# A change to a kernel

A Trainium2 kernel in Tile for eight cores. Each change is traced through the code before it is run; then its result is given, and at the end why.

## The inputs

From the reference program:

~~~python
kernel_name = 'mk_xattn_ffn_d1_seqx_r4_fa5268'
~~~

The reference program's inputs, by name, type and shape, before any split over the cores:

~~~text
x: bfloat16 [16, 512, 256]
ctx_768: bfloat16 [16, 1601, 192]
L0_xattn_Wq: bfloat16 [256, 256]
L0_xattn_Wk: bfloat16 [192, 256]
L0_xattn_Wv: bfloat16 [192, 256]
L0_xattn_Wo: bfloat16 [256, 256]
L0_xattn_bo: bfloat16 [256]
L0_ffn_w_gate: bfloat16 [704, 256]
L0_ffn_w_up: bfloat16 [704, 256]
L0_ffn_w_down: bfloat16 [256, 704]
~~~

## The kernel

This version passes the check below.

~~~python
from concourse import mybir
import concourse.bass as bass
from concourse.masks import make_identity
A = mybir.AluOpType
AF = mybir.ActivationFunctionType
AX = mybir.AxisListType
F32 = mybir.dt.float32
BF = mybir.dt.bfloat16
I32 = mybir.dt.int32
PSUM = bass.MemoryType.PSUM
B = 2
N = 512
M = 1601
NCH = 13
MT = 65
D = 256
C = 192
FF = 704
def input_shard_spec():
    core = ("core_a", "core_b", "hbm")
    return {"x": (core, None, None), "ctx_768": (core, None, None)}
class Kern:
    def __init__(self, tc, ins, outs):
        self.tc, self.nc, self.ins, self.out = tc, tc.nc, ins, outs[0]
    def quant(self, src, P, F, dst, pre, pool_tt):
        nc, w = self.nc, self.work
        nb = F // 16
        blk = lambda ap: ap.rearrange("p (b k) -> p b k", k=16)
        bc = lambda ap: ap.unsqueeze(2).to_broadcast([P, nb, 16])
        tt = nc.gpsimd.tensor_tensor if pool_tt else nc.vector.tensor_tensor
        am = w.tile([P, nb], F32, name="q_am", tag="q_am")
        sc = w.tile([P, nb], F32, name="q_sc", tag="q_sc")
        r = w.tile([P, nb], F32, name="q_r", tag="q_r")
        v = w.tile([P, F], F32, name="q_v", tag="q_v")
        e = w.tile([P, F], I32, name="q_e", tag="q_e", bufs=1)
        m = w.tile([P, F], BF, name="q_m", tag="q_m")
        t = w.tile([P, F], BF, name="q_t", tag="q_t")
        q = w.tile([P, F], BF, name="q_q", tag="q_q")
        nc.vector.tensor_reduce(out=am[:], in_=blk(src), axis=AX.X, op=A.max, apply_absolute_value=True)
        nc.vector.tensor_scalar(out=sc[:], in0=am[:], scalar1=pre / 6.0, scalar2=1e-12, op0=A.mult, op1=A.max)
        nc.vector.reciprocal(out=r[:], in_=sc[:])
        nc.vector.tensor_scalar(out=r[:], in0=r[:], scalar1=pre * (1.0 - 2.0 ** -20), scalar2=None, op0=A.mult)
        tt(out=blk(v[:]), in0=blk(src), in1=bc(r[:]), op=A.mult)
        nc.vector.tensor_scalar(out=e[:], in0=v[:].bitcast(I32), scalar1=0x7F800000, scalar2=None, op0=A.bitwise_and)
        nc.vector.tensor_scalar(out=m[:], in0=e[:].bitcast(F32), scalar1=1.0, scalar2=96.0, op0=A.max, op1=A.mult)
        tt(out=t[:], in0=v[:], in1=m[:], op=A.add)
        tt(out=q[:], in0=t[:], in1=m[:], op=A.subtract)
        tt(out=blk(dst), in0=blk(q[:]), in1=bc(sc[:]), op=A.mult)
    def consts(self):
        nc, k = self.nc, self.keep
        self.ident_b = k.tile([128, 128], BF, name="ident_b")
        self.ident_f = k.tile([128, 128], F32, name="ident_f")
        make_identity(nc, self.ident_b[:])
        make_identity(nc, self.ident_f[:])
        self.mhalf = k.tile([128, 4], F32, name="mhalf")
        nc.gpsimd.memset(self.mhalf[:], -0.5)
    def load(self):
        nc, k, ins = self.nc, self.keep, self.ins
        self.xs, self.cs = [], []
        for b in range(B):
            self.xs.append(k.tile([128, 4, D], BF, name=f"xs{b}"))
            self.cs.append(k.tile([128, NCH, C], BF, name=f"cs{b}"))
        self.wq_r = k.tile([128, 2, D], BF, name="wq_r")
        self.wk_r = k.tile([128, 2, D], BF, name="wk_r")
        self.wv = k.tile([128, 2, D], BF, name="wv")
        self.wo = k.tile([128, 2, D], BF, name="wo")
        self.bo = k.tile([128, D], BF, name="bo")
        def ld_x(b, eng):
            eng.dma_start(out=self.xs[b][:], in_=ins["x"][b].rearrange("(t p) d -> p t d", p=128))
        def ld_c(b, eng, eng2):
            src = ins["ctx_768"][b][0:1536].rearrange("(p c) k -> p c k", c=12)
            for i, e in ((0, eng), (1, eng2)):
                e.dma_start(out=self.cs[b][:, 6 * i:6 * i + 6, :], in_=src[:, 6 * i:6 * i + 6, :])
            eng2.dma_start(out=self.cs[b][0:MT, 12, :], in_=ins["ctx_768"][b][1536:M])
        ld_x(0, nc.sync)
        ld_c(0, nc.scalar, nc.sync)
        nc.scalar.dma_start(out=self.wk_r[:, 0, :], in_=ins["L0_xattn_Wk"][0:128])
        nc.scalar.dma_start(out=self.wk_r[0:64, 1, :], in_=ins["L0_xattn_Wk"][128:C])
        nc.sync.dma_start(out=self.wq_r[:], in_=ins["L0_xattn_Wq"][:, :].rearrange("(k p) e -> p k e", p=128))
        nc.scalar.dma_start(out=self.wv[:, 0, :], in_=ins["L0_xattn_Wv"][0:128])
        nc.scalar.dma_start(out=self.wv[0:64, 1, :], in_=ins["L0_xattn_Wv"][128:C])
        ld_x(1, nc.sync)
        ld_c(1, nc.sync, nc.sync)
        nc.sync.dma_start(out=self.wo[:], in_=ins["L0_xattn_Wo"][:, :].rearrange("(k p) e -> p k e", p=128))
        nc.sync.dma_start(out=self.bo[:], in_=ins["L0_xattn_bo"][:].unsqueeze(0).to_broadcast([128, D]))
        self.wg_r = k.tile([128, 6, D], BF, name="wg_r")
        self.wu_r = k.tile([128, 6, D], BF, name="wu_r")
        self.wd_r = k.tile([128, 2, FF], BF, name="wd_r")
        for t, nm in ((self.wg_r, "L0_ffn_w_gate"), (self.wu_r, "L0_ffn_w_up")):
            nc.sync.dma_start(out=t[:, 0:5, :], in_=ins[nm][0:640].rearrange("(i p) k -> p i k", p=128))
            nc.sync.dma_start(out=t[0:64, 5, :], in_=ins[nm][640:FF])
        nc.sync.dma_start(out=self.wd_r[:], in_=ins["L0_ffn_w_down"][:, :].rearrange("(i p) k -> p i k", p=128))
    def pads(self):
        nc, k = self.nc, self.keep
        self.wq = k.tile([128, 2, 16, 32], BF, name="wq")
        self.wk = k.tile([128, 2, 16, 32], BF, name="wk")
        nc.vector.memset(self.wk[:], 0.0)
        nc.vector.memset(self.wq[:], 0.0)
        nc.vector.tensor_copy(out=self.wk[:, 0, :, 0:16], in_=self.wk_r[:, 0, :].rearrange("p (h d) -> p h d", d=16))
        nc.vector.tensor_copy(out=self.wk[0:64, 1, :, 0:16], in_=self.wk_r[0:64, 1, :].rearrange("p (h d) -> p h d", d=16))
        for i in range(2):
            nc.vector.tensor_scalar(out=self.wq[:, i, :, 0:16], in0=self.wq_r[:, i, :].rearrange("p (h d) -> p h d", d=16),
                                    scalar1=0.25, scalar2=None, op0=A.mult)
        self.va = [k.tile([128, NCH, 16, 32], BF, name=f"va{b}") for b in range(B)]
        for b in range(B):
            nc.gpsimd.memset(self.va[b][:], 0.0)
            nc.gpsimd.memset(self.va[b][:, :, :, 16:17], 1.0)
    def ln(self, src, P, T, dst, tag):
        nc, w = self.nc, self.work
        st = w.tile([128, T, 6], F32, name="ln_st" + tag, tag="ln_st" + tag)
        mv = w.tile([128, T, 2], F32, name="ln_mv" + tag, tag="ln_mv" + tag)
        rs = w.tile([128, T], F32, name="ln_rs" + tag, tag="ln_rs" + tag)
        for t in range(T):
            nc.vector.bn_stats(out=st[:, t, :], in_=src(t))
        for t in range(T):
            nc.vector.bn_aggr(out=mv[:, t, :], in_=st[:, t, :])
        nc.vector.tensor_scalar(out=rs[:], in0=mv[:, :, 1], scalar1=1e-5, scalar2=None, op0=A.add)
        nc.gpsimd.tensor_tensor(out=rs[:], in0=rs[:], in1=self.mhalf[:, 0:T], op=A.pow)
        for t in range(T):
            nc.vector.tensor_scalar(out=dst(t), in0=src(t), scalar1=mv[:, t, 0:1], scalar2=rs[:, t:t + 1],
                                    op0=A.subtract, op1=A.mult)
    def evict(self, out, in_, i):
        if i % 2 and self.startup:
            self.nc.scalar.copy(out=out, in_=in_)
        else:
            self.nc.vector.tensor_copy(out=out, in_=in_)
    def ps_m(self, shape, dt):
        return self.psm.tile(shape, dt, name="pm", tag="m")
    def ps_big(self, shape, dt):
        return self.pss.tile(shape, dt, name="psb", tag="s")
    def prep(self, b):
        nc, k, w = self.nc, self.keep, self.work
        self.startup = b == 0
        xn = w.tile([128, 4, D], BF, name="xn", tag="xn", bufs=1)
        xT = w.tile([128, 2, N], BF, name="xT", tag="xT", bufs=1)
        self.ln(lambda t: self.xs[b][:, t, :], 128, 4, lambda t: xn[:, t, :], "1")
        cT0 = w.tile([128, M], BF, name="cT0", tag="cT0", bufs=1)
        cT1 = w.tile([64, M], BF, name="cT1", tag="cT1", bufs=1)
        n = 0
        for part, (dst, w0, pw) in enumerate(((cT0, 0, 128), (cT1, 128, 64))):
            for c0 in range(0, NCH, 8):
                cc = list(range(c0, min(NCH, c0 + 8)))
                ps = self.ps_m([128, 1024], BF)
                tot = 0
                for c in cc:
                    mm = 128 if c < 12 else MT
                    nc.tensor.transpose(ps[0:pw, (c - c0) * 128:(c - c0) * 128 + mm], self.cs[b][0:mm, c, w0:w0 + pw],
                                        self.ident_b[0:mm, 0:mm])
                    tot += mm
                self.evict(dst[0:pw, c0 * 128:c0 * 128 + tot], ps[0:pw, 0:tot], n)
                n += 1
        for kk in range(2):
            ps = self.ps_m([128, 1024], BF)
            for t in range(4):
                nc.tensor.transpose(ps[:, t * 128:(t + 1) * 128], xn[:, t, kk * 128:(kk + 1) * 128], self.ident_b[:])
            self.evict(xT[:, kk, :], ps[:, 0:N], n)
            n += 1
        self.kT[b], self.qT[b] = [], []
        for g in range(4):
            kt = k.tile([128, NCH * 128], BF, name=f"kT{b}{g}")
            nc.gpsimd.memset(kt[:, M:NCH * 128], 0.0)
            qt = k.tile([128, N], BF, name=f"qT{b}{g}")
            self.kT[b].append(kt)
            self.qT[b].append(qt)
            ps = self.ps_m([128, N], F32)
            for kk in range(2):
                nc.tensor.matmul(ps[:], lhsT=self.wq[:, kk, 4 * g:4 * g + 4, :], rhs=xT[:, kk, :], start=kk == 0, stop=kk == 1)
            self.evict(qt[:], ps[:], n)
            n += 1
            for m0 in range(0, M, 512):
                mm = min(512, M - m0)
                ps = self.ps_m([128, 512], F32)
                nc.tensor.matmul(ps[:, 0:mm], lhsT=self.wk[:, 0, 4 * g:4 * g + 4, :], rhs=cT0[:, m0:m0 + mm], start=True, stop=False)
                nc.tensor.matmul(ps[:, 0:mm], lhsT=self.wk[0:64, 1, 4 * g:4 * g + 4, :], rhs=cT1[:, m0:m0 + mm], start=False, stop=True)
                self.evict(kt[:, m0:m0 + mm], ps[:, 0:mm], n)
                n += 1
            if g == 0:
                for c in range(NCH):
                    mm = 128 if c < 12 else MT
                    ps = self.ps_m([128, 512], F32)
                    nc.tensor.matmul(ps[0:mm, 0:D], lhsT=cT0[:, c * 128:c * 128 + mm], rhs=self.wv[:, 0, :], start=True, stop=False)
                    nc.tensor.matmul(ps[0:mm, 0:D], lhsT=cT1[:, c * 128:c * 128 + mm], rhs=self.wv[0:64, 1, :], start=False, stop=True)
                    self.evict(self.va[b][0:mm, c, :, 0:16], ps[0:mm, 0:D].rearrange("p (h d) -> p h d", d=16), n)
                    n += 1
    def attn(self, b, after_group):
        nc, w = self.nc, self.work
        blocks = [(g, c, j) for g in range(4) for c in range(NCH) for j in range(4)]
        o = {}
        for u0 in range(0, len(blocks), 3):
            bl = blocks[u0:u0 + 3]
            s = self.pss.tile([128, 1536], F32, name="s", tag="s")
            p = self.pp.tile([128, 1536], BF, name="p", tag="p")
            for i, (g, c, j) in enumerate(bl):
                r = slice(32 * j, 32 * j + 32)
                nc.tensor.matmul(s[:, i * 512:(i + 1) * 512], lhsT=self.kT[b][g][r, c * 128:c * 128 + 128],
                                 rhs=self.qT[b][g][r, :], start=True, stop=True)
            pr = 128 if any(c < 12 for _, c, _ in bl) else MT
            nc.scalar.activation(out=p[0:pr, 0:512 * len(bl)], in_=s[0:pr, 0:512 * len(bl)], func=AF.Exp)
            done = []
            for i, (g, c, j) in enumerate(bl):
                mm = 128 if c < 12 else MT
                if g not in o:
                    o[g] = self.pso.tile([128, 512], F32, name="o", tag="o")
                nc.tensor.matmul(o[g][32 * j:32 * j + 32, :], lhsT=self.va[b][0:mm, c, 4 * g + j, :],
                                 rhs=p[0:mm, i * 512:(i + 1) * 512], start=c == 0, stop=c == NCH - 1)
                if c == NCH - 1 and j == 3:
                    done.append(g)
            for g in done:
                self.norm(b, g, o[g])
                after_group(g)
    def norm(self, b, g, o):
        nc, w = self.nc, self.work
        os = w.tile([128, 512], F32, name="os", tag="os", bufs=1)
        nc.vector.tensor_copy(out=os[:], in_=o[:])
        ps = self.ps_m([128, 512], F32)
        for t in range(4):
            nc.tensor.transpose(ps[:, t * 128:(t + 1) * 128], os[:, t * 128:(t + 1) * 128], self.ident_f[:])
        v = ps[:].rearrange("p (t h e) -> p t h e", t=4, h=4)
        rc = w.tile([128, 4, 4], F32, name="rc", tag="rc")
        nc.vector.reciprocal(out=rc[:], in_=v[:, :, :, 16])
        for t in range(4):
            nc.vector.tensor_tensor(out=self.on[b][:, t, 64 * g:64 * g + 64].rearrange("p (h d) -> p h d", d=16), in0=v[:, t, :, 0:16],
                                    in1=rc[:, t, :].unsqueeze(2).to_broadcast([128, 4, 16]), op=A.mult)
    def weights(self):
        nc, k, w = self.nc, self.keep, self.work
        self.wgT = k.tile([128, 2, FF], BF, name="wgT")
        self.wuT = k.tile([128, 2, FF], BF, name="wuT")
        self.wdT = k.tile([128, 6, D], BF, name="wdT")
        for src, dst in ((self.wg_r, self.wgT), (self.wu_r, self.wuT)):
            wq = src
            for i0, ni, P in ((0, 2, 128), (2, 2, 128), (4, 1, 128), (5, 1, 64)):
                self.quant(src[0:P, i0:i0 + ni, :].rearrange("p i k -> p (i k)"), P, ni * D,
                           wq[0:P, i0:i0 + ni, :].rearrange("p i k -> p (i k)"), 1.0, True)
            for kk in range(2):
                ps = self.ps_m([128, 1024], BF)
                for i in range(6):
                    P = 128 if i < 5 else 64
                    nc.tensor.transpose(ps[:, i * 128:i * 128 + P], wq[0:P, i, kk * 128:(kk + 1) * 128], self.ident_b[0:P, 0:P])
                nc.vector.tensor_copy(out=dst[:, kk, :], in_=ps[:, 0:FF])
        wq = self.wd_r
        for i in range(2):
            self.quant(self.wd_r[:, i, :], 128, FF, wq[:, i, :], 1.0, True)
        for c0, nch in ((0, 4), (4, 2)):
            ps = self.ps_m([128, 1024], BF)
            for c in range(c0, c0 + nch):
                P = 128 if c < 5 else 64
                for i in range(2):
                    nc.tensor.transpose(ps[0:P, (c - c0) * 256 + i * 128:(c - c0) * 256 + i * 128 + 128], wq[:, i, c * 128:c * 128 + P],
                                        self.ident_b[:])
            for c in range(c0, c0 + nch):
                P = 128 if c < 5 else 64
                nc.vector.tensor_copy(out=self.wdT[0:P, c, :], in_=ps[0:P, (c - c0) * 256:(c - c0) * 256 + 256])
    def ffn(self, b, t):
        nc, w = self.nc, self.work
        psb = self.ps_m([128, 1024], BF)
        for kk in range(2):
            nc.tensor.transpose(psb[:, kk * 128:(kk + 1) * 128], self.on[b][:, t, kk * 128:(kk + 1) * 128], self.ident_b[:])
        oT = w.tile([128, 2, 128], BF, name="oT", tag="oT")
        nc.vector.tensor_copy(out=oT[:].rearrange("p k n -> p (k n)"), in_=psb[:, 0:256])
        xb = w.tile([128, D], F32, name="xb", tag="xb")
        nc.gpsimd.tensor_tensor(out=xb[:], in0=self.xs[b][:, t, :], in1=self.bo[:], op=A.add)
        ps = self.ps_m([128, 512], F32)
        for kk in range(2):
            nc.tensor.matmul(ps[:, 0:D], lhsT=oT[:, kk, :], rhs=self.wo[:, kk, :], start=kk == 0, stop=kk == 1)
        x1 = w.tile([128, D], F32, name="x1", tag="x1")
        nc.vector.tensor_tensor(out=x1[:], in0=ps[:, 0:D], in1=xb[:], op=A.add)
        h0 = w.tile([128, D], F32, name="h0", tag="h0")
        self.ln(lambda _: x1[:], 128, 1, lambda _: h0[:], "2")
        hq = w.tile([128, D], BF, name="hq", tag="hq")
        self.quant(h0[:], 128, D, hq[:], 1.0, False)
        psb = self.ps_m([128, 1024], BF)
        for kk in range(2):
            nc.tensor.transpose(psb[:, kk * 128:(kk + 1) * 128], hq[:, kk * 128:(kk + 1) * 128], self.ident_b[:])
        hT = w.tile([128, 2, 128], BF, name="hT", tag="hT")
        nc.vector.tensor_copy(out=hT[:].rearrange("p k n -> p (k n)"), in_=psb[:, 0:256])
        h2 = w.tile([128, FF], F32, name="h2", tag="h2")
        for f0 in range(0, FF, 256):
            fw = min(256, FF - f0)
            ps = self.ps_m([128, 512], F32)
            for o0, wT in ((0, self.wgT), (256, self.wuT)):
                for kk in range(2):
                    nc.tensor.matmul(ps[:, o0:o0 + fw], lhsT=hT[:, kk, :], rhs=wT[:, kk, f0:f0 + fw], start=kk == 0, stop=kk == 1)
            th = w.tile([128, 256], F32, name="th", tag="th")
            nc.scalar.activation(out=th[:, 0:fw], in_=ps[:, 0:fw], func=AF.Tanh, scale=0.5)
            w1 = w.tile([128, 256], F32, name="w1", tag="w1")
            nc.vector.scalar_tensor_tensor(out=w1[:, 0:fw], in0=th[:, 0:fw], scalar=1.0, in1=ps[:, 0:fw], op0=A.add, op1=A.mult)
            nc.vector.tensor_tensor(out=h2[:, f0:f0 + fw], in0=w1[:, 0:fw], in1=ps[:, 256:256 + fw], op=A.mult)
        gq = w.tile([128, FF], BF, name="gq", tag="gq")
        self.quant(h2[:], 128, FF, gq[:], 0.5, False)
        psb = self.ps_m([128, 1024], BF)
        gT = w.tile([128, 6, 128], BF, name="gT", tag="gT", bufs=1)
        for i in range(6):
            P = 128 if i < 5 else 64
            nc.tensor.transpose(psb[0:P, i * 128:(i + 1) * 128], gq[:, i * 128:i * 128 + P], self.ident_b[:])
        nc.vector.tensor_copy(out=gT[:, 0:5, :].rearrange("p i n -> p (i n)"), in_=psb[:, 0:640])
        nc.vector.tensor_copy(out=gT[0:64, 5, :], in_=psb[0:64, 640:768])
        ps = self.ps_m([128, 512], F32)
        for i in range(6):
            P = 128 if i < 5 else 64
            nc.tensor.matmul(ps[:, 0:D], lhsT=gT[0:P, i, :], rhs=self.wdT[0:P, i, :], start=i == 0, stop=i == 5)
        nc.vector.tensor_tensor(out=self.mine[b][:, t, :], in0=ps[:, 0:D], in1=x1[:], op=A.add)
    def gather(self, b):
        nc, tc = self.nc, self.tc
        mine, every = self.mine[b], self.every[b]
        with tc.collective(replica_groups=[list(range(8))], shared_outs=[every[:]], sems=1) as cc:
            (recv,) = cc.sems
            cc.remote_dma_broadcast_einops(every[:], mine[:].rearrange("p t d -> p (t d)"), remote_sem=recv, repeat="R p f -> S p R f")
            cc.wait_inc(recv, 16, acquire=[every[:]])
        ov = self.out[:, :, :].rearrange("(r b) (t p) d -> b p r t d", b=B, p=128)[b]
        ev = every[:].rearrange("p r (t d) -> p r t d", t=4)
        for r in range(8):
            (nc.sync if r % 2 else nc.scalar).dma_start(out=ov[:, r], in_=ev[:, r])
    def run(self):
        tc = self.tc
        with (
            tc.tile_pool(name="keep", bufs=1) as self.keep,
            tc.tile_pool(name="work", bufs=2) as self.work,
            tc.tile_pool(name="pp", bufs=3) as self.pp,
            tc.tile_pool(name="pss", bufs=2, space=PSUM) as self.pss,
            tc.tile_pool(name="pso", bufs=1, space=PSUM) as self.pso,
            tc.tile_pool(name="psm", bufs=1, space=PSUM) as self.psm,
        ):
            k = self.keep
            self.kT, self.qT = {}, {}
            self.mine = [k.tile([128, 4, D], BF, name=f"mine{b}") for b in range(B)]
            self.on = [k.tile([128, 4, D], BF, name=f"on{b}") for b in range(B)]
            self.every = [k.tile([128, 8, 4 * D], BF, name=f"every{b}") for b in range(B)]
            self.load()
            self.consts()
            self.pads()
            self.prep(0)
            self.startup = False
            def ag0(g):
                if g == 0:
                    self.prep(1)
                if g == 1:
                    self.weights()
            def ag1(g):
                self.ffn(0, g)
            self.attn(0, ag0)
            self.attn(1, ag1)
            self.gather(0)
            for t in range(4):
                self.ffn(1, t)
            self.gather(1)
def kernel(tc, ins, outs):
    Kern(tc, ins, outs).run()
~~~

## The check

Each version is built for the chip and then run in the instruction-level simulator with its race detector on. The run must end, and the outputs must be finite and agree with the reference within bounds. A version can fail by a data race, a semaphore race, a deadlock, NaN or inf, wrong values, a read of memory that it has not written, or a refusal by the build. The simulator fills memory that was never written with NaN and refuses most reads of bytes that still belong to an earlier tile. Tile gives a tile its slot at its first write; tiles of one tag take their slots in the order in which the code first writes them, while other ready work may be reordered; a deadlock over slots is found when the kernel is built. The race detector takes semaphore waits and drains, with what follows from them, as order. Queue order serves between TensorE's matmuls and transposes, except in the row-tile case below; on another engine it does not order a compute instruction's write after an earlier compute instruction's read, whatever the distance. It also counts as data races, when nothing orders them, two engines on one PSUM bank and 32-partition quadrant, reads included; two matmuls from different row tiles of one tiling mode into one bank and quadrant; and two Pool instructions in which different Q7 cores both read or both write the same 16 partitions, the cores being counted from each operand's start partition. A wait on an engine's compute instruction covers its earlier compute instructions. Most reads of SBUF or PSUM bytes last written under another tensor's name are refused, padding included.

## Change 1, to the kernel above

~~~diff
--- before.py
+++ after.py
@@ -101,9 +101,8 @@
         for i in range(2):
             nc.vector.tensor_scalar(out=self.wq[:, i, :, 0:16], in0=self.wq_r[:, i, :].rearrange("p (h d) -> p h d", d=16),
                                     scalar1=0.25, scalar2=None, op0=A.mult)
-        self.va = [k.tile([128, NCH, 16, 32], BF, name=f"va{b}") for b in range(B)]
+        self.va = [k.tile([128, NCH, 16, 17], BF, name=f"va{b}") for b in range(B)]
         for b in range(B):
-            nc.gpsimd.memset(self.va[b][:], 0.0)
             nc.gpsimd.memset(self.va[b][:, :, :, 16:17], 1.0)
     def ln(self, src, P, T, dst, tag):
         nc, w = self.nc, self.work
@@ -119,137 +118,168 @@
         for t in range(T):
             nc.vector.tensor_scalar(out=dst(t), in0=src(t), scalar1=mv[:, t, 0:1], scalar2=rs[:, t:t + 1],
                                     op0=A.subtract, op1=A.mult)
-    def evict(self, out, in_, i):
-        if i % 2 and self.startup:
+    def evict(self, out, in_):
+        self.ev += 1
+        if self.ev % 2 and self.startup:
             self.nc.scalar.copy(out=out, in_=in_)
         else:
             self.nc.vector.tensor_copy(out=out, in_=in_)
     def ps_m(self, shape, dt):
-        return self.psm.tile(shape, dt, name="pm", tag="m")
-    def ps_big(self, shape, dt):
-        return self.pss.tile(shape, dt, name="psb", tag="s")
-    def prep(self, b):
-        nc, k, w = self.nc, self.keep, self.work
-        self.startup = b == 0
-        xn = w.tile([128, 4, D], BF, name="xn", tag="xn", bufs=1)
-        xT = w.tile([128, 2, N], BF, name="xT", tag="xT", bufs=1)
-        self.ln(lambda t: self.xs[b][:, t, :], 128, 4, lambda t: xn[:, t, :], "1")
-        cT0 = w.tile([128, M], BF, name="cT0", tag="cT0", bufs=1)
-        cT1 = w.tile([64, M], BF, name="cT1", tag="cT1", bufs=1)
-        n = 0
+        return self.psm_cur.tile(shape, dt, name="pm", tag="m")
+    def ctx_T(self, b):
+        nc, k = self.nc, self.keep
+        cT0, cT1 = self.cT[b] = (self.work.tile([128, M], BF, name="cT0", tag="cT0", bufs=1),
+                                 self.work.tile([64, M], BF, name="cT1", tag="cT1", bufs=1))
         for part, (dst, w0, pw) in enumerate(((cT0, 0, 128), (cT1, 128, 64))):
             for c0 in range(0, NCH, 8):
-                cc = list(range(c0, min(NCH, c0 + 8)))
                 ps = self.ps_m([128, 1024], BF)
                 tot = 0
-                for c in cc:
+                for c in range(c0, min(NCH, c0 + 8)):
                     mm = 128 if c < 12 else MT
                     nc.tensor.transpose(ps[0:pw, (c - c0) * 128:(c - c0) * 128 + mm], self.cs[b][0:mm, c, w0:w0 + pw],
                                         self.ident_b[0:mm, 0:mm])
                     tot += mm
-                self.evict(dst[0:pw, c0 * 128:c0 * 128 + tot], ps[0:pw, 0:tot], n)
-                n += 1
+                self.evict(dst[0:pw, c0 * 128:c0 * 128 + tot], ps[0:pw, 0:tot])
+                yield
+    def x_T(self, b):
+        nc, w = self.nc, self.work
+        xn = w.tile([128, 4, D], BF, name="xn", tag="xn", bufs=1)
+        self.xT[b] = w.tile([128, 2, N], BF, name="xT", tag="xT", bufs=1)
+        self.ln(lambda t: self.xs[b][:, t, :], 128, 4, lambda t: xn[:, t, :], "1")
+        yield
+        ps = self.ps_m([128, 1024], BF)
         for kk in range(2):
-            ps = self.ps_m([128, 1024], BF)
             for t in range(4):
-                nc.tensor.transpose(ps[:, t * 128:(t + 1) * 128], xn[:, t, kk * 128:(kk + 1) * 128], self.ident_b[:])
-            self.evict(xT[:, kk, :], ps[:, 0:N], n)
-            n += 1
-        self.kT[b], self.qT[b] = [], []
-        for g in range(4):
-            kt = k.tile([128, NCH * 128], BF, name=f"kT{b}{g}")
-            nc.gpsimd.memset(kt[:, M:NCH * 128], 0.0)
-            qt = k.tile([128, N], BF, name=f"qT{b}{g}")
-            self.kT[b].append(kt)
-            self.qT[b].append(qt)
-            ps = self.ps_m([128, N], F32)
-            for kk in range(2):
-                nc.tensor.matmul(ps[:], lhsT=self.wq[:, kk, 4 * g:4 * g + 4, :], rhs=xT[:, kk, :], start=kk == 0, stop=kk == 1)
-            self.evict(qt[:], ps[:], n)
-            n += 1
-            for m0 in range(0, M, 512):
-                mm = min(512, M - m0)
-                ps = self.ps_m([128, 512], F32)
-                nc.tensor.matmul(ps[:, 0:mm], lhsT=self.wk[:, 0, 4 * g:4 * g + 4, :], rhs=cT0[:, m0:m0 + mm], start=True, stop=False)
-                nc.tensor.matmul(ps[:, 0:mm], lhsT=self.wk[0:64, 1, 4 * g:4 * g + 4, :], rhs=cT1[:, m0:m0 + mm], start=False, stop=True)
-                self.evict(kt[:, m0:m0 + mm], ps[:, 0:mm], n)
-                n += 1
-            if g == 0:
-                for c in range(NCH):
-                    mm = 128 if c < 12 else MT
-                    ps = self.ps_m([128, 512], F32)
-                    nc.tensor.matmul(ps[0:mm, 0:D], lhsT=cT0[:, c * 128:c * 128 + mm], rhs=self.wv[:, 0, :], start=True, stop=False)
-                    nc.tensor.matmul(ps[0:mm, 0:D], lhsT=cT1[:, c * 128:c * 128 + mm], rhs=self.wv[0:64, 1, :], start=False, stop=True)
-                    self.evict(self.va[b][0:mm, c, :, 0:16], ps[0:mm, 0:D].rearrange("p (h d) -> p h d", d=16), n)
-                    n += 1
-    def attn(self, b, after_group):
-        nc, w = self.nc, self.work
-        blocks = [(g, c, j) for g in range(4) for c in range(NCH) for j in range(4)]
-        o = {}
-        for u0 in range(0, len(blocks), 3):
-            bl = blocks[u0:u0 + 3]
-            s = self.pss.tile([128, 1536], F32, name="s", tag="s")
-            p = self.pp.tile([128, 1536], BF, name="p", tag="p")
-            for i, (g, c, j) in enumerate(bl):
-                r = slice(32 * j, 32 * j + 32)
-                nc.tensor.matmul(s[:, i * 512:(i + 1) * 512], lhsT=self.kT[b][g][r, c * 128:c * 128 + 128],
-                                 rhs=self.qT[b][g][r, :], start=True, stop=True)
-            pr = 128 if any(c < 12 for _, c, _ in bl) else MT
-            nc.scalar.activation(out=p[0:pr, 0:512 * len(bl)], in_=s[0:pr, 0:512 * len(bl)], func=AF.Exp)
-            done = []
-            for i, (g, c, j) in enumerate(bl):
+                nc.tensor.transpose(ps[:, kk * 512 + t * 128:kk * 512 + (t + 1) * 128], xn[:, t, kk * 128:(kk + 1) * 128], self.ident_b[:])
+        self.evict(self.xT[b][:].rearrange("p k n -> p (k n)"), ps[:])
+        yield
+    def qk(self, b, g):
+        nc, k = self.nc, self.keep
+        cT0, cT1 = self.cT[b]
+        xT = self.xT[b]
+        kt = self.kT[b][g] = k.tile([128, NCH * 128], BF, name=f"kT{b}{g}")
+        qt = self.qT[b][g] = k.tile([128, N], BF, name=f"qT{b}{g}")
+        nc.gpsimd.memset(kt[:, M:NCH * 128], 0.0)
+        for m0 in range(0, M, 512):
+            mm = min(512, M - m0)
+            ps = self.ps_m([128, 512], F32)
+            nc.tensor.matmul(ps[:, 0:mm], lhsT=self.wk[:, 0, 4 * g:4 * g + 4, :], rhs=cT0[:, m0:m0 + mm], start=True, stop=False)
+            nc.tensor.matmul(ps[:, 0:mm], lhsT=self.wk[0:64, 1, 4 * g:4 * g + 4, :], rhs=cT1[:, m0:m0 + mm], start=False, stop=True)
+            self.evict(kt[:, m0:m0 + mm], ps[:, 0:mm])
+            yield
+        ps = self.ps_m([128, N], F32)
+        for kk in range(2):
+            nc.tensor.matmul(ps[:], lhsT=self.wq[:, kk, 4 * g:4 * g + 4, :], rhs=xT[:, kk, :], start=kk == 0, stop=kk == 1)
+        self.evict(qt[:], ps[:])
+        yield
+    def vproj(self, b):
+        nc = self.nc
+        cT0, cT1 = self.cT[b]
+        for c0 in range(0, NCH, 2):
+            nc2 = min(2, NCH - c0)
+            ps = self.ps_m([128, 512], F32)
+            for c in range(c0, c0 + nc2):
                 mm = 128 if c < 12 else MT
-                if g not in o:
-                    o[g] = self.pso.tile([128, 512], F32, name="o", tag="o")
-                nc.tensor.matmul(o[g][32 * j:32 * j + 32, :], lhsT=self.va[b][0:mm, c, 4 * g + j, :],
-                                 rhs=p[0:mm, i * 512:(i + 1) * 512], start=c == 0, stop=c == NCH - 1)
-                if c == NCH - 1 and j == 3:
-                    done.append(g)
-            for g in done:
-                self.norm(b, g, o[g])
-                after_group(g)
-    def norm(self, b, g, o):
-        nc, w = self.nc, self.work
-        os = w.tile([128, 512], F32, name="os", tag="os", bufs=1)
-        nc.vector.tensor_copy(out=os[:], in_=o[:])
+                o = (c - c0) * D
+                nc.tensor.matmul(ps[0:mm, o:o + D], lhsT=cT0[:, c * 128:c * 128 + mm], rhs=self.wv[:, 0, :], start=True, stop=False)
+                nc.tensor.matmul(ps[0:mm, o:o + D], lhsT=cT1[:, c * 128:c * 128 + mm], rhs=self.wv[0:64, 1, :], start=False, stop=True)
+            mm = 128 if c0 < 12 else MT
+            self.evict(self.va[b][0:mm, c0:c0 + nc2, :, 0:16].rearrange("p c h d -> p (c h) d"),
+                       ps[0:mm, 0:D * nc2].rearrange("p (h d) -> p h d", d=16))
+            yield
+    def phase(self, b, n0, W):
+        per = 512 // W
+        for sg in range(4 // per):
+            pairs = [(sg * per + gl, c) for c in range(NCH) for gl in range(per)]
+            for i in range(NCH):
+                for j in range(4):
+                    yield dict(b=b, n0=n0, W=W, j=j, pairs=pairs[i * per:(i + 1) * per], first=i == 0, last=i == NCH - 1, sg=sg)
+    def scores(self, un):
+        nc = self.nc
+        s = self.pss.tile([128, 1536], F32, name="s", tag="s")
+        for i, bk in enumerate(un):
+            r = slice(32 * bk["j"], 32 * bk["j"] + 32)
+            W = bk["W"]
+            for q, (g, c) in enumerate(bk["pairs"]):
+                nc.tensor.matmul(s[:, i * 512 + q * W:i * 512 + (q + 1) * W], lhsT=self.kT[bk["b"]][g][r, c * 128:c * 128 + 128],
+                                 rhs=self.qT[bk["b"]][g][r, bk["n0"]:bk["n0"] + W], start=True, stop=True)
+        return s
+    def exp(self, un, s):
+        p = self.pp.tile([128, 1536], BF, name="p", tag="p")
+        self.nc.scalar.activation(out=p[:, 0:512 * len(un)], in_=s[:, 0:512 * len(un)], func=AF.Exp)
+        return p
+    def av(self, un, p):
+        nc = self.nc
+        done = None
+        for i, bk in enumerate(un):
+            W, j, b = bk["W"], bk["j"], bk["b"]
+            per = 512 // W
+            for q, (g, c) in enumerate(bk["pairs"]):
+                mm = 128 if c < 12 else MT
+                gl = g % per
+                nc.tensor.matmul(self.o[32 * j:32 * j + 17, gl * W:(gl + 1) * W], lhsT=self.va[b][0:mm, c, 4 * g + j, :],
+                                 rhs=p[0:mm, i * 512 + q * W:i * 512 + (q + 1) * W], start=bk["first"] and q == 0, stop=c == NCH - 1,
+                                 skip_group_check=True)
+            if bk["last"] and j == 3:
+                done = bk
+                self.norm_a(bk)
+        return done
+    def norm_a(self, bk):
+        bk["os"] = os = self.work.tile([128, 512], F32, name="os", tag="os")
+        self.nc.vector.tensor_copy(out=os[:], in_=self.o[:])
+    def norm_b(self, bk):
+        nc, w, os = self.nc, self.work, bk["os"]
+        b, W, sg = bk["b"], bk["W"], bk["sg"]
         ps = self.ps_m([128, 512], F32)
         for t in range(4):
             nc.tensor.transpose(ps[:, t * 128:(t + 1) * 128], os[:, t * 128:(t + 1) * 128], self.ident_f[:])
         v = ps[:].rearrange("p (t h e) -> p t h e", t=4, h=4)
         rc = w.tile([128, 4, 4], F32, name="rc", tag="rc")
         nc.vector.reciprocal(out=rc[:], in_=v[:, :, :, 16])
-        for t in range(4):
-            nc.vector.tensor_tensor(out=self.on[b][:, t, 64 * g:64 * g + 64].rearrange("p (h d) -> p h d", d=16), in0=v[:, t, :, 0:16],
-                                    in1=rc[:, t, :].unsqueeze(2).to_broadcast([128, 4, 16]), op=A.mult)
-    def weights(self):
-        nc, k, w = self.nc, self.keep, self.work
+        nt = W // 128
+        per = 512 // W
+        for gl in range(per):
+            g = sg * per + gl
+            t0 = bk["n0"] // 128
+            for tl in range(nt):
+                i = gl * nt + tl
+                nc.vector.tensor_tensor(out=self.on[b][:, t0 + tl, 64 * g:64 * g + 64].rearrange("p (h d) -> p h d", d=16),
+                                        in0=v[:, i, :, 0:16], in1=rc[:, i, :].unsqueeze(2).to_broadcast([128, 4, 16]), op=A.mult)
+        yield
+    def w_quant(self):
+        for src in (self.wg_r, self.wu_r):
+            for i0, ni, P in ((0, 2, 128), (2, 2, 128), (4, 1, 128), (5, 1, 64)):
+                ap = src[0:P, i0:i0 + ni, :].rearrange("p i k -> p (i k)")
+                self.quant(ap, P, ni * D, ap, 1.0, True)
+                yield
+        for i in range(2):
+            self.quant(self.wd_r[:, i, :], 128, FF, self.wd_r[:, i, :], 1.0, True)
+            yield
+    def w_T(self):
+        nc, k = self.nc, self.keep
         self.wgT = k.tile([128, 2, FF], BF, name="wgT")
         self.wuT = k.tile([128, 2, FF], BF, name="wuT")
         self.wdT = k.tile([128, 6, D], BF, name="wdT")
         for src, dst in ((self.wg_r, self.wgT), (self.wu_r, self.wuT)):
-            wq = src
-            for i0, ni, P in ((0, 2, 128), (2, 2, 128), (4, 1, 128), (5, 1, 64)):
-                self.quant(src[0:P, i0:i0 + ni, :].rearrange("p i k -> p (i k)"), P, ni * D,
-                           wq[0:P, i0:i0 + ni, :].rearrange("p i k -> p (i k)"), 1.0, True)
             for kk in range(2):
                 ps = self.ps_m([128, 1024], BF)
                 for i in range(6):
                     P = 128 if i < 5 else 64
-                    nc.tensor.transpose(ps[:, i * 128:i * 128 + P], wq[0:P, i, kk * 128:(kk + 1) * 128], self.ident_b[0:P, 0:P])
+                    nc.tensor.transpose(ps[:, i * 128:i * 128 + P], src[0:P, i, kk * 128:(kk + 1) * 128], self.ident_b[0:P, 0:P])
                 nc.vector.tensor_copy(out=dst[:, kk, :], in_=ps[:, 0:FF])
-        wq = self.wd_r
-        for i in range(2):
-            self.quant(self.wd_r[:, i, :], 128, FF, wq[:, i, :], 1.0, True)
+                yield
         for c0, nch in ((0, 4), (4, 2)):
             ps = self.ps_m([128, 1024], BF)
             for c in range(c0, c0 + nch):
                 P = 128 if c < 5 else 64
                 for i in range(2):
-                    nc.tensor.transpose(ps[0:P, (c - c0) * 256 + i * 128:(c - c0) * 256 + i * 128 + 128], wq[:, i, c * 128:c * 128 + P],
-                                        self.ident_b[:])
-            for c in range(c0, c0 + nch):
-                P = 128 if c < 5 else 64
-                nc.vector.tensor_copy(out=self.wdT[0:P, c, :], in_=ps[0:P, (c - c0) * 256:(c - c0) * 256 + 256])
+                    nc.tensor.transpose(ps[0:P, (c - c0) * 256 + i * 128:(c - c0) * 256 + i * 128 + 128],
+                                        self.wd_r[:, i, c * 128:c * 128 + P], self.ident_b[:])
+            nf = 4 if c0 == 0 else 1
+            nc.vector.tensor_copy(out=self.wdT[:, c0:c0 + nf, :].rearrange("p c d -> p (c d)"), in_=ps[:, 0:256 * nf])
+            if c0:
+                nc.vector.tensor_copy(out=self.wdT[0:64, 5, :], in_=ps[0:64, 256:512])
+            yield
     def ffn(self, b, t):
         nc, w = self.nc, self.work
         psb = self.ps_m([128, 1024], BF)
@@ -259,6 +289,7 @@
         nc.vector.tensor_copy(out=oT[:].rearrange("p k n -> p (k n)"), in_=psb[:, 0:256])
         xb = w.tile([128, D], F32, name="xb", tag="xb")
         nc.gpsimd.tensor_tensor(out=xb[:], in0=self.xs[b][:, t, :], in1=self.bo[:], op=A.add)
+        yield
         ps = self.ps_m([128, 512], F32)
         for kk in range(2):
             nc.tensor.matmul(ps[:, 0:D], lhsT=oT[:, kk, :], rhs=self.wo[:, kk, :], start=kk == 0, stop=kk == 1)
@@ -268,11 +299,13 @@
         self.ln(lambda _: x1[:], 128, 1, lambda _: h0[:], "2")
         hq = w.tile([128, D], BF, name="hq", tag="hq")
         self.quant(h0[:], 128, D, hq[:], 1.0, False)
+        yield
         psb = self.ps_m([128, 1024], BF)
         for kk in range(2):
             nc.tensor.transpose(psb[:, kk * 128:(kk + 1) * 128], hq[:, kk * 128:(kk + 1) * 128], self.ident_b[:])
         hT = w.tile([128, 2, 128], BF, name="hT", tag="hT")
         nc.vector.tensor_copy(out=hT[:].rearrange("p k n -> p (k n)"), in_=psb[:, 0:256])
+        yield
         h2 = w.tile([128, FF], F32, name="h2", tag="h2")
         for f0 in range(0, FF, 256):
             fw = min(256, FF - f0)
@@ -280,6 +313,7 @@
             for o0, wT in ((0, self.wgT), (256, self.wuT)):
                 for kk in range(2):
                     nc.tensor.matmul(ps[:, o0:o0 + fw], lhsT=hT[:, kk, :], rhs=wT[:, kk, f0:f0 + fw], start=kk == 0, stop=kk == 1)
+            yield "hold"
             th = w.tile([128, 256], F32, name="th", tag="th")
             nc.scalar.activation(out=th[:, 0:fw], in_=ps[:, 0:fw], func=AF.Tanh, scale=0.5)
             w1 = w.tile([128, 256], F32, name="w1", tag="w1")
@@ -287,61 +321,133 @@
             nc.vector.tensor_tensor(out=h2[:, f0:f0 + fw], in0=w1[:, 0:fw], in1=ps[:, 256:256 + fw], op=A.mult)
         gq = w.tile([128, FF], BF, name="gq", tag="gq")
         self.quant(h2[:], 128, FF, gq[:], 0.5, False)
+        yield
         psb = self.ps_m([128, 1024], BF)
-        gT = w.tile([128, 6, 128], BF, name="gT", tag="gT", bufs=1)
+        gT = w.tile([128, 6, 128], BF, name="gT", tag="gT")
         for i in range(6):
             P = 128 if i < 5 else 64
             nc.tensor.transpose(psb[0:P, i * 128:(i + 1) * 128], gq[:, i * 128:i * 128 + P], self.ident_b[:])
         nc.vector.tensor_copy(out=gT[:, 0:5, :].rearrange("p i n -> p (i n)"), in_=psb[:, 0:640])
         nc.vector.tensor_copy(out=gT[0:64, 5, :], in_=psb[0:64, 640:768])
+        yield
         ps = self.ps_m([128, 512], F32)
         for i in range(6):
             P = 128 if i < 5 else 64
             nc.tensor.matmul(ps[:, 0:D], lhsT=gT[0:P, i, :], rhs=self.wdT[0:P, i, :], start=i == 0, stop=i == 5)
         nc.vector.tensor_tensor(out=self.mine[b][:, t, :], in0=ps[:, 0:D], in1=x1[:], op=A.add)
-    def gather(self, b):
+        yield
+    def gather(self, b, t0, nt):
         nc, tc = self.nc, self.tc
-        mine, every = self.mine[b], self.every[b]
+        mine, every = self.mine[b][:, t0:t0 + nt, :], self.every.tile([128, 8, nt * D], BF, name=f"every{b}{t0}")
         with tc.collective(replica_groups=[list(range(8))], shared_outs=[every[:]], sems=1) as cc:
             (recv,) = cc.sems
-            cc.remote_dma_broadcast_einops(every[:], mine[:].rearrange("p t d -> p (t d)"), remote_sem=recv, repeat="R p f -> S p R f")
+            cc.remote_dma_broadcast_einops(every[:], mine.rearrange("p t d -> p (t d)"), remote_sem=recv, repeat="R p f -> S p R f")
             cc.wait_inc(recv, 16, acquire=[every[:]])
         ov = self.out[:, :, :].rearrange("(r b) (t p) d -> b p r t d", b=B, p=128)[b]
-        ev = every[:].rearrange("p r (t d) -> p r t d", t=4)
+        ev = every[:].rearrange("p r (t d) -> p r t d", t=nt)
         for r in range(8):
-            (nc.sync if r % 2 else nc.scalar).dma_start(out=ov[:, r], in_=ev[:, r])
+            nc.sync.dma_start(out=ov[:, r, t0:t0 + nt], in_=ev[:, r])
+    def drain(self, gen):
+        for _ in gen:
+            pass
+    def main(self):
+        nc = self.nc
+        stream = []
+        for b, n0, W in ((0, 0, 512), (1, 0, 256), (1, 256, 128), (1, 384, 128)):
+            stream += list(self.phase(b, n0, W))
+        units = [stream[i:i + 3] for i in range(0, len(stream), 3)]
+        queue = []
+        state = dict(hold=None, active=[])
+        def chain(*gens):
+            for g in gens:
+                yield from g
+        def step():
+            if state["hold"] is not None:
+                g = state["hold"]
+            else:
+                while len(state["active"]) < 2 and queue:
+                    state["active"].append(queue.pop(0))
+                if not state["active"]:
+                    return
+                g = state["active"].pop(0)
+            try:
+                r = next(g)
+            except StopIteration:
+                state["hold"] = None
+                step()
+                return
+            if r == "hold":
+                state["hold"] = g
+            else:
+                state["hold"] = None
+                state["active"].append(g)
+        queue.append(chain(self.v0, *[self.qk(0, g) for g in range(1, 4)], self.x_T(1), self.ctx_T(1),
+                           *[self.qk(1, g) for g in range(4)], self.vproj(1), self.w_T()))
+        wq = self.w_quant()
+        ss = {0: self.scores(units[0]), 1: self.scores(units[1])}
+        for u, un in enumerate(units):
+            p = self.exp(un, ss.pop(u))
+            if u + 2 < len(units):
+                ss[u + 2] = self.scores(units[u + 2])
+            done = self.av(un, p)
+            if done is not None:
+                if u == len(units) - 1:
+                    return done
+                self.drain(self.norm_b(done))
+                if done["b"] == 0 and done["sg"] == 3:
+                    queue += [self.ffn(0, t) for t in range(4)]
+                    queue.append(self.gath_gen(0, 0, 4))
+                if done["b"] == 1 and done["n0"] == 0 and done["sg"] == 1:
+                    queue += [chain(self.ffn(1, 0)), chain(self.ffn(1, 1)), self.gath_gen(1, 0, 2)]
+                if done["n0"] == 256:
+                    queue += [chain(self.ffn(1, 2))]
+            else:
+                step()
+            if u % 6 == 5:
+                next(wq, None)
+            if u == len(units) - 2:
+                while state["active"] or queue:
+                    step()
+    def gath_gen(self, b, t0, nt):
+        yield
+        yield
+        self.gather(b, t0, nt)
     def run(self):
         tc = self.tc
         with (
             tc.tile_pool(name="keep", bufs=1) as self.keep,
             tc.tile_pool(name="work", bufs=2) as self.work,
             tc.tile_pool(name="pp", bufs=3) as self.pp,
-            tc.tile_pool(name="pss", bufs=2, space=PSUM) as self.pss,
+            tc.tile_pool(name="every", bufs=1) as self.every,
             tc.tile_pool(name="pso", bufs=1, space=PSUM) as self.pso,
             tc.tile_pool(name="psm", bufs=1, space=PSUM) as self.psm,
         ):
             k = self.keep
-            self.kT, self.qT = {}, {}
+            self.ev = 0
+            self.kT, self.qT, self.cT, self.xT = [{}, {}], [{}, {}], {}, {}
             self.mine = [k.tile([128, 4, D], BF, name=f"mine{b}") for b in range(B)]
             self.on = [k.tile([128, 4, D], BF, name=f"on{b}") for b in range(B)]
-            self.every = [k.tile([128, 8, 4 * D], BF, name=f"every{b}") for b in range(B)]
+            self.o = self.pso.tile([128, 512], F32, name="o")
             self.load()
             self.consts()
+            self.nc.vector.memset(self.o[:], 0.0)
             self.pads()
-            self.prep(0)
+            self.startup = True
+            with tc.tile_pool(name="pst", bufs=6, space=PSUM) as self.psm_cur:
+                self.drain(self.ctx_T(0))
+                self.drain(self.x_T(0))
+                self.drain(self.qk(0, 0))
+                self.v0 = self.vproj(0)
+                next(self.v0)
+                next(self.v0)
             self.startup = False
-            def ag0(g):
-                if g == 0:
-                    self.prep(1)
-                if g == 1:
-                    self.weights()
-            def ag1(g):
-                self.ffn(0, g)
-            self.attn(0, ag0)
-            self.attn(1, ag1)
-            self.gather(0)
-            for t in range(4):
-                self.ffn(1, t)
-            self.gather(1)
+            self.psm_cur = self.psm
+            with tc.tile_pool(name="pss", bufs=2, space=PSUM, reuse_waits="tile") as self.pss:
+                with tc.manual_schedule(engines={mybir.EngineType.PE, mybir.EngineType.Activation}):
+                    done = self.main()
+            with tc.tile_pool(name="pst2", bufs=6, space=PSUM, reuse_waits="tile") as self.psm_cur:
+                self.drain(self.norm_b(done))
+                self.drain(self.ffn(1, 3))
+                self.gather(1, 2, 2)
 def kernel(tc, ins, outs):
     Kern(tc, ins, outs).run()
~~~

### Trace

1. Hunks in order.
 - `va` shrinks to `[128, NCH, 16, 17]` and loses its zero memset; the ones column 16 stays.
 - `evict` counts in `self.ev`; `ps_m` reads `self.psm_cur`.
 - `prep` splits into the generators `ctx_T`, `x_T`, `qk`, `vproj`. The new `vproj` packs two chunks per bank.
 - `attn` becomes `phase`/`scores`/`exp`/`av` on one persistent `self.o`; `norm` becomes `norm_a`/`norm_b`, with `os` at two bufs.
 - `weights` splits into `w_quant`/`w_T`.
 - `ffn` gains yields and a "hold"; `gT` gets two bufs.
 - `gather` takes `t0, nt`, with `every` tiles from a new pool and output DMAs on sync.
 - `main` interleaves the generators over 139 units. `run` opens pools `pst`, `pss`, `pst2`.

2. `va` bytes. Is anything unwritten read? `av` reads `va[b][0:mm, c, 4*g+j, :]`, 17 columns. Column 16 comes from the Pool memset and 0:16 from `vproj`'s evict. At c=12, mm=65 for both evict and read. The merge `p c h d -> p (c h) d` has strides 272 and 17, and 272 = 16*17, so it is legal. Closed by the evict plus the memset.

3. `self.o`. Matmuls write partitions 32j..32j+16, while `norm_a` copies all 128. Partitions 32j+17..32j+31 hold zeros from `self.nc.vector.memset(self.o[:], 0.0)`, made under the same tile and never overwritten. The later fp32 transpose therefore meets finite data.

4. Written bits in `o`. W=512: start at c=0 per quadrant j. W=256: the first block has pairs (g0,0),(g1,0); q=0 starts and clears bank × quadrant j, and q=1 finds clear bits on its own columns and overwrites. W=128 does the same with four pairs. The Trainium skill's PSUM page allows exactly this: one `first_mm` per bank × quadrant, then disjoint columns. Later trips c=1..12 have start False and accumulate.

5. `vproj` bank. Columns 0:256 complete before the second chunk's start=True, which clears bits but not data. The last trip c0=12 has one chunk, 65 rows and 256 columns. No partial sum is lost.

6. Row tiles. In `scores`, each block fills its own bank i from row tile j, and its q slices share j. The slot returns at unit u+2 with another j. The write then depends on `exp(u)`, which reads the previous contents and is emitted before `scores(u+2)`. That wait orders the two row tiles. `av` starts at SBUF partition 0 with K 128 or 65, so one row position serves `o`.

7. `exp` reads all 128 rows even at c=12. `kt[:, M:NCH*128]` is memset to zero and lhsT takes 128 columns, so every row is written. The last unit has 2 blocks, since 208+104+52+52 = 416 = 138*3+2, and `512 * len(un)` limits the read.

8. Banks: pso 1 + psm 1 + pst 6 = 8; then pss 2*3 = 6 in place of pst; then pst2 6 in place of pss. SBUF: `va` falls by 2*13*16*15*2 = 12480 bytes, `os` adds 2048, `gT` adds 1536, and `every` is 16+8+8 KiB against 32 KiB before. No growth.

9. Does the feeding chain stay ahead? The steps skip done units 17, 34, 51 and 69. v0's remaining 5 chunks fall at units 0-4; chunk c=4,5 at unit 0 precedes block 16 in unit 5. qk(0,1) is at 5-9, while scores for block 52 (unit 17) are emitted at u=15. qk(0,2) is at 10-14; qk(0,3) at 15, 16, 18-20. x_T(1) is at 21-22, ctx_T(1) at 23-26, qk(1,*) at 27-33 and 35-47, vproj(1) at 48-50 and 52-55. Unit 69, the first with b=1, is scored at u=67. All are traced in time.

10. Weights. w_T runs at 56-61: wg 56-57, wu 58-59, wd 60-61. `w_quant` fires at u=5,11,...,59: wg by 23, wu by 47, wd at 53 and 59. The first wd transpose is at 60, one unit after the last quant. Tight but in order.

11. Can a held psm tile meet `norm_b`, given one psm buf? An ffn costs 9 steps: three plain, three hold, three plain. Steps begin at u=70. By done unit 86, 16 steps have run, ending with the fifth turns of ffn(0,0) and ffn(0,1): no hold. By 103, 32 steps have run, ending with ffn(0,3)'s yield after gq: no hold. By 121, 49 steps have run, ending with ffn(1,1)'s third turn: no hold. No tile is held at any of them.

12. Does `while state["active"] or queue` drop a held generator at u=137? A held one is in neither list. Step 50 is u=122; ffn(1,1) holds and finishes its gq turn at 123-126; ffn(1,1) and gath_gen(1) take 127-130. At 131 `gather(1,0,2)` is traced and ffn(1,2) takes its first step; 132 and 133 are plain; 134-136 are holds. At 137 the ordinary `step()` yields plainly after gq, hold becomes None and active holds ffn(1,2). The loop then finishes it. The trap is missed by one unit.

13. Gather order. `gather(0,0,4)` follows the ends of all four ffn(0,t); `gather(1,0,2)` follows ffn(1,0) and ffn(1,1); `gather(1,2,2)` follows ffn(1,2) and ffn(1,3). Output slices t 0:4, 0:2 and 2:4 tile the range. The `every` tiles have distinct names, like the kT tiles in `keep`, so none reuses another's slot.

14. Slots across yields. x1, xb, hq and gq live across turns, with at most two active ffns and two bufs. cT0, cT1, xn and xT have one buf and are rewritten only after qk(0,3) in one chain. Manual PE/ACT order: exp(u), scores(u+2), av(u), step; tanh follows exp(u+1), whose scores are already emitted. No cycle appears.

15. `norm_b` indices: i = gl*nt+tl matches column gl*W+tl*128 of `o`; for n0=384, t0=3 and nt=1. Right. `wdT` copies: 4 chunks, then chunk 4 whole, then 64 rows of chunk 5. Every read row is written.

16. The builder code for `manual_schedule`, `reuse_waits="tile"` and a collective inside the manual block is not printed.

17. Weighing: no fault was found. The riskiest new access is the full-height copy of `self.o` with only 17 rows per quadrant computed, closed by the memset of `self.o`. Next is the drain loop at unit 137, closed by the step count. The forecast is that it will pass.

Verdict before the run: it passes the check (chance of passing: 81 in 100).

### Result

The version passed the check.

## Why change 1 passed

A near version deadlocked:

~~~text
concourse.bass_interp.DeadlockException: Deadlock detected!
Tile xb_1573 (needed by I-1574, InstTensorTensor from kernel.py::291) is waiting for a slot of tag 'xb' (without tag= or offset=, a tile's tag is its name) of pool 'work' (bufs=2); all of that tag's slots are held by xb_1529, xb_1551.
Tile oT_1571 (needed by I-1572, InstTensorCopy from kernel.py::289) is waiting for a slot of tag 'oT' (without tag= or offset=, a tile's tag is its name) of pool 'work' (bufs=2); all of that tag's slots are held by oT_1527, oT_1549.
Tile pm_1590 (needed by I-1591, InstMatmult from kernel.py::295) is waiting for a slot of tag 'm' of pool 'psm' (bufs=1); all of that tag's slots are held by pm_1568.
[cut]
~~~

From that version to this one:

~~~diff
--- before.py
+++ after.py
@@ -324,5 +324,5 @@
         yield
         psb = self.ps_m([128, 1024], BF)
-        gT = w.tile([128, 6, 128], BF, name="gT", tag="gT", bufs=1)
+        gT = w.tile([128, 6, 128], BF, name="gT", tag="gT")
         for i in range(6):
             P = 128 if i < 5 else 64
@@ -366,5 +366,5 @@
                 g = state["hold"]
             else:
-                while len(state["active"]) < 3 and queue:
+                while len(state["active"]) < 2 and queue:
                     state["active"].append(queue.pop(0))
                 if not state["active"]:
@@ -382,5 +382,5 @@
                 state["hold"] = None
                 state["active"].append(g)
-        queue.append(chain(self.vproj(0), *[self.qk(0, g) for g in range(1, 4)], self.x_T(1), self.ctx_T(1),
+        queue.append(chain(self.v0, *[self.qk(0, g) for g in range(1, 4)], self.x_T(1), self.ctx_T(1),
                            *[self.qk(1, g) for g in range(4)], self.vproj(1), self.w_T()))
         wq = self.w_quant()
@@ -438,4 +438,7 @@
                 self.drain(self.x_T(0))
                 self.drain(self.qk(0, 0))
+                self.v0 = self.vproj(0)
+                next(self.v0)
+                next(self.v0)
             self.startup = False
             self.psm_cur = self.psm
~~~

The place most easily broken is the interleaving of `ffn` generators around one PSUM slot. Each `ffn` keeps `oT` and `xb` across a yield, in two slots each, while tag `m` of `psm` has one.

The near version let three run: `len(state["active"]) < 3`. Its message shows the third one's `oT_1571` and `xb_1573` waiting on slots held by the first two. I-1591, likely the first `ffn`'s `wo` matmul, waits for `pm_1590`, because `pm_1568` holds the slot. `pm_1568` is likely the third one's transpose output, freed only by the copy into `oT_1571`. That copy needs an `oT` slot that the matmul must free. The cycle closes.

`len(state["active"]) < 2` makes live tiles equal slots. `gT` needs the same: at units 84 and 85 both `ffn` write a `gT` before either reads it, at 87 and 88. With `bufs=1` the second copy would wait on a matmul that needs the `m` slot held by the second one's transposes (not run alone). Dropping `bufs=1` gives two slots.

The rule, from the message and the code: on a fixed engine order, tiles alive across a yield must not outnumber their tag's slots when the instructions that free them come in that order behind work that needs the new tile's slot.

On a chip. No chip run of this version is shown, and a pass in the simulator leaves that open.

The trace in hindsight. The forecast was right. Step 14 decided it: "at most two active ffns and two bufs". It did not spell out the cycle through the single `m` slot; step 11 checked that slot only against `norm_b`.

The schedule recounts: 139 units, nine yields per `ffn`, 16, 32 and 49 steps before units 86, 103 and 121, and a plain yield at 137. Bytes 12480, 2048 and 1536 also hold.

Step 14's "No cycle appears" leans partly on the unprinted `manual_schedule`, which step 16 admits. The pass settles that build doubt, the collective inside the manual block included.

To carry over. When generators are interleaved on a fixed engine order, count for each tag the tiles alive across yields against its slots, and follow who frees a shared single-slot PSUM tag.
